# A change to a kernel

A Trainium2 kernel in Tile. Each change is traced through the code before it is run; then its result is given, and at the end why.

## The inputs

The reference program's inputs, by name, type and shape:

~~~text
L0_attn_a_batch: float32 [2, 2048, 256]
L0_attn_a_W_qkv: float32 [256, 768]
L0_attn_a_u_qkv: float32 [768]
L0_attn_a_sigma_qkv: float32 [1]
L0_attn_a_W_proj: float32 [256, 256]
L0_attn_a_u_proj: float32 [256]
L0_attn_a_sigma_proj: float32 [1]
L0_attn_b_W1: float32 [256, 256]
L0_attn_b_b1: float32 [256]
L0_attn_b_W2: float32 [16, 256]
L0_attn_b_b2: float32 [16]
L0_attn_b_W3: float32 [16, 256]
L0_attn_b_b3: float32 [16]
L0_attn_b_A: float32 [256, 16]
L0_ffn_gate_w: float32 [8, 256]
L0_ffn_gate_b: float32 [8]
L0_ffn_w1: float32 [8, 256, 256]
L0_ffn_b1: float32 [8, 256]
L0_ffn_w3: float32 [8, 256, 256]
L0_ffn_b3: float32 [8, 256]
L0_ffn_w2: float32 [8, 256, 256]
L0_ffn_b2: float32 [8, 256]
L0_ffn_ws1: float32 [512, 256]
L0_ffn_bs1: float32 [512]
L0_ffn_ws3: float32 [512, 256]
L0_ffn_bs3: float32 [512]
L0_ffn_ws2: float32 [256, 512]
L0_ffn_bs2: float32 [256]
~~~

## The kernel

This version passes the check below. Parts that the changes do not touch are left out, as marked.

~~~python
from contextlib import ExitStack
import concourse.bass as bass
import concourse.tile as tile
from concourse import mybir
from concourse._compat import with_exitstack
from concourse.masks import make_identity
F32 = mybir.dt.float32
BF16 = mybir.dt.bfloat16
I32 = mybir.dt.int32
AF = mybir.ActivationFunctionType
ALU = mybir.AluOpType
AX = mybir.AxisListType
PSUM = bass.MemoryType.PSUM
P = 128
D = 256
B = 2
N = 2048
H = 16
HD = 16
NG = 4
CH = 512
NB = CH // P
NCH = N // CH
TC = B * NCH
E = 8
TOPK = 2
SH = 512
NS = 16
NZ = D + 2 * NS
EPS = 1e-5
MASKED = -1e30
BLK = N // P
EB = (TOPK * N + E * (P - 1)) // P
WE = 3 * 2 * D
BE = 3 * D
XTS = 3
XNS = 4
FW = 8
WORDS = -(-EB // FW)
QTS = 6
KTS = NG * (NCH + 1)
LOW = -3e38
LAG = 3
# ... lines 44 to 67 left out
):
    nc = tc.nc
    const = ctx.enter_context(tc.tile_pool(name="const", bufs=1))
    small = ctx.enter_context(tc.tile_pool(name="small", bufs=3))
    X = []
    for c in range(TC):
        t = const.tile([P, NB, D], F32, tag=f"x{c}", name=f"x{c}")
        X.append(t)
    def load_x(c):
        return X[c], x[c * CH:(c + 1) * CH, :].rearrange("(n p) d -> p n d", p=P)
    for c in range(2):
        nc.sync.dma_start(*load_x(c))
    ident = const.tile([P, P], F32, tag="ident", name="ident")
    make_identity(nc, ident)
    nhalf = const.tile([P, NB], F32, tag="nhalf", name="nhalf")
    nc.gpsimd.memset(nhalf, -0.5)
    def stat_steps(xc, nm, halves=False):
        st = small.tile([P, NB, 6], F32, tag="lnst", name=f"lnst_{nm}")
        mv = small.tile([P, NB, 2], F32, tag="lnmv", name=f"lnmv_{nm}")
        ve = small.tile([P, NB], F32, tag="lnve", name=f"lnve_{nm}")
        rs = small.tile([P, NB], F32, tag="lnrs", name=f"lnrs_{nm}")
        for i in range(NB):
            nc.vector.bn_stats(st[:, i, :], xc[:, i, :])
            nc.vector.bn_aggr(mv[:, i, :], st[:, i, :])
            if i == 1 and halves:
                yield 1
        nc.vector.tensor_scalar_add(ve, mv[:, :, 1], EPS)
# ... lines 95 to 97 left out
    def norm_steps(xc, xn, nm, stats=None, eng=None):
        mv, rs = stats or (yield from stat_steps(xc, nm))
        for i in range(NB):
            (eng or nc.vector).tensor_scalar(
                xn[:, i, :], xc[:, i, :], mv[:, i, 0:1], rs[:, i:i + 1], ALU.subtract, ALU.mult
            )
        yield 1
    def flip_steps(xn, xT, bank, nm):
        for d in range(2):
            ps = bank(f"flip_{nm}_{d}")
            for i in range(NB):
                nc.tensor.transpose(
                    ps[:, i * P:(i + 1) * P], xn[:, i, d * P:(d + 1) * P], ident
                )
            nc.scalar.copy(xT[:, d, :], ps)
            yield 1
    XS = [tc.dram_tile([EB * P, D], F32, name=f"xs{b}") for b in range(B)]
    YS = [tc.dram_tile([EB * P, D], F32, name=f"ys{b}") for b in range(B)]
    with tc.tile_pool(name="aw", bufs=1) as aw, ExitStack() as aw_ctx:
        maskq = aw.tile([P, CH], F32, tag="maskq", name="maskq")
# ... lines 118 to 122 left out
        junk = aw.tile([P, CH], BF16, tag="junk", name="junk")
        zeros = aw.tile([P, D], F32, tag="zeros", name="zeros")
        nc.gpsimd.memset(zeros, 0.0)
        later = [load_x(c) for c in range(2, TC)]
        later += [
            (t.rearrange("(p r) d -> p r d", p=P)[:, r, :], zeros) for t in XS for r in range(EB)
        ]
        heads = ident.rearrange("p (j r) -> p j r", r=32)
        kbias = aw.tile([P, 1], F32, tag="kbias", name="kbias")
        nc.vector.reduce_sum(kbias, heads[:, :, HD], axis=AX.X)
        qsel = aw.tile([P, 1], F32, tag="qsel", name="qsel")
        nc.vector.reduce_sum(qsel, heads[:, :, 0:HD], axis=AX.XY)
        nc.vector.tensor_scalar(qsel, qsel, HD ** -0.5, None, ALU.mult)
        nmax = []
        for i in range(2):
            t = aw.tile([P, NB, 32], F32, tag=f"nmax{i}", name=f"nmax{i}")
            nc.gpsimd.memset(t, 0.0)
            nmax.append(t)
        KT = []
        for i in range(KTS):
            t = aw.tile([P, CH], F32, tag=f"kT{i}", name=f"kT{i}")
            KT.append(t)
        V = []
        for c in range(NCH):
            t = aw.tile([P, NB, H, 32], F32, tag=f"v{c}", name=f"v{c}")
            V.append(t)
        ptp = aw_ctx.enter_context(tc.tile_pool(name="ptp", bufs=6))
        def wide(nm):
            return ptp.tile([P, 2, CH], F32, tag="pt", name=nm).rearrange("p a n -> p (a n)")
        def load_w(w_d, u_d, s_d, cols, nm):
            w = aw.tile([P, 2, cols], F32, tag=f"w_{nm}", name=f"w_{nm}")
            nc.scalar.dma_start(w, w_d.rearrange("(c p) n -> p c n", p=P))
            if cols > D:
                u = wide(f"u_{nm}")[:, 0:cols]
            else:
                u = aw.tile([P, cols], F32, tag="u", name=f"u_{nm}")
            nc.scalar.dma_start(u, u_d.partition_broadcast(P))
            sp = aw.tile([P, 1], F32, tag=f"sp_{nm}", name=f"sp_{nm}")
            nc.scalar.dma_start(sp, s_d.rearrange("a b -> (a b)").partition_broadcast(P))
            return w, u, sp
        loaded = load_w(wqkv, uqkv, sqkv, 3 * D, "qkv")
        w_qkv = loaded[0]
        ones = aw.tile([P, P], F32, tag="ones", name="ones")
        nc.gpsimd.memset(ones, 1.0)
        def spectral(w, u, sp, cols, nm, bank):
            n = cols // P
            v = aw.tile([P, 2], F32, tag=f"v_{nm}", name=f"v_{nm}")
            for c in range(2):
                nc.vector.tensor_tensor_reduce(
                    wide(f"t_{nm}_{c}")[:, 0:cols], w[:, c, :], u, 1.0, 0.0, ALU.mult, ALU.add, v[:, c:c + 1]
                )
            ps = bank(f"psr_{nm}")
# ... lines 175 to 180 left out
            r = aw.tile([P, n], F32, tag=f"r_{nm}", name=f"r_{nm}")
            nc.vector.tensor_copy(r, ps[:, 0:n])
            s = aw.tile([P, 2], F32, tag=f"s_{nm}", name=f"s_{nm}")
# ... lines 184 to 189 left out
            f = aw.tile([P, 1], F32, tag=f"f_{nm}", name=f"f_{nm}")
            ru = aw.tile([P, 1], F32, tag=f"ru_{nm}", name=f"ru_{nm}")
# ... lines 192 to 198 left out
        with ExitStack() as ac:
            xnp = ac.enter_context(tc.tile_pool(name="xnp", bufs=1))
            xtp = ac.enter_context(tc.tile_pool(name="xtp", bufs=3))
            skp = ac.enter_context(tc.tile_pool(name="skp", bufs=2))
            qtp = ac.enter_context(tc.tile_pool(name="qtp", bufs=QTS))
            oap = ac.enter_context(tc.tile_pool(name="oap", bufs=2))
            otp = ac.enter_context(tc.tile_pool(name="otp", bufs=2))
            okp = ac.enter_context(tc.tile_pool(name="okp", bufs=1))
            ps_st = ac.enter_context(tc.tile_pool(name="ps_st", bufs=2, space=PSUM))
            ps_m = ac.enter_context(tc.tile_pool(name="ps_m", bufs=4, space=PSUM))
# ... lines 209 to 211 left out
            LAST = (1, 0)
            def bank(nm):
                return ps_m.tile([P, CH], F32, tag="mm", name=nm)
            def prepare(b, c, g):
                if g == 0:
                    xn = xnp.tile([P, NB, D], F32, tag="xn", name=f"xna_{b}_{c}")
                    yield from norm_steps(
                        X[b * NCH + c], xn, f"a{b}_{c}", stats.pop((b, c)), nc.gpsimd
                    )
                    t = xnT[b, c] = xtp.tile([P, 2, CH], F32, tag="xnT", name=f"xnTa_{b}_{c}")
# ... lines 222 to 229 left out
                qT[b, g, c] = qtp.tile(
                    [P, CH], F32, tag=f"qT{g}" if held else "qT", name=f"qT_{b}_{g}_{c}",
                    bufs=1 if held else QTS,
                )
                nc.scalar.activation(qT[b, g, c], ps, AF.Identity, scale=factors["q"])
                sk = skp.tile([P, CH], F32, tag="sk", name=f"sk_{b}_{g}_{c}")
# ... lines 236 to 244 left out
            def make_v(b, c, i):
# ... lines 246 to 253 left out
                nc.vector.tensor_scalar(
                    V[c][:, i:i + 2].rearrange("p n h r -> p (n h) r")[:, :, 0:HD],
                    ps.rearrange("p (n d) -> p n d", d=HD), factors["k"], None, ALU.mult,
                )
            class Maxima:
                def __init__(self, b, c, g):
                    self.unit, self.q = (b, c, g), qT[b, g, c]
                    self.part = small.tile(
                        [P, NB, 4, NCH], F32, tag="part", name=f"part_{b}_{g}_{c}"
                    )
                    self.full = [(kc, i) for kc in range(c) for i in range(NB)] + [(c, NB - 1)]
                    self.diag = [(c, i) for i in reversed(range(NB - 1))]
                    self.left = len(self.full) + len(self.diag)
                def pick(self, n):
                    self.left -= 1
                    for k, (_, i) in enumerate(self.diag):
                        if (i + 1) * P == n:
                            return self.diag.pop(k)
                    return self.full.pop(0) if self.full else self.diag.pop(0)
                def step(self, kc, i, j0):
                    b, c, g = self.unit
                    last = kc == c
                    n = (i + 1) * P if last else CH
                    pair = []
                    for j in range(j0, j0 + 2):
# ... lines 279 to 285 left out
                    for j, ps in pair:
                        m = self.part[:, i, j, kc:kc + 1]
                        if last:
                            nc.vector.tensor_tensor_reduce(
                                junk[:, :n], ps[:, :n], maskq[:, CH - n:], 1.0, LOW,
                                ALU.add, ALU.max, m,
                            )
                        else:
                            nc.vector.reduce_max(m, ps[:, :n], axis=AX.X)
            def shift(b, c, g, part, t):
                nc.vector.tensor_reduce(
                    t[:, :, 0:4], part[:, :, :, 0:c + 1], AX.X, ALU.max, negate=True
                )
                tt = small.tile([P, NB * 32], F32, tag="nmt", name=f"nmt_{b}_{g}_{c}", bufs=2)
                nc.vector.transpose(tt, t.rearrange("p n r -> p (n r)"))
                rows = qT[b, g, c][HD::32, :].rearrange("j (n a t) -> j n a t", a=4, t=32)
                for a in range(4):
                    nc.sync.dma_start(
                        rows[:, :, a, :],
                        tt[32 * a:32 * a + 4, :].rearrange("j (n t) -> j n t", t=32),
                    )
            acc = {}
            def softmaxes(b, c, g):
                q = qT[b, g, c]
                for n, kb in enumerate([*range(NB * c, NB * (c + 1)), *range(NB * c)]):
                    diag = kb >= NB * c
                    off = (kb - NB * c) * P if diag else 0
                    ks = slice((kb % NB) * P, (kb % NB + 1) * P)
                    k = kT[b, g, kb // NB]
                    pts = []
                    for h in range(2):
                        st = ps_st.tile([P, 2, CH], F32, tag="st", name=f"st_{b}_{g}_{c}_{kb}_{h}")
# ... lines 318 to 322 left out
                        pt = ptp.tile([P, 2, CH], F32, tag="pt", name=f"pt_{b}_{g}_{c}_{kb}_{h}")
# ... lines 324 to 332 left out
            def values(b, c, g, n, kb, off, pts):
# ... lines 334 to 339 left out
                if n == 0:
                    acc[b, c, g] = oap.tile([P, CH], F32, tag="oa", name=f"oa_{b}_{g}_{c}")
                    nc.scalar.copy(acc[b, c, g], o)
                else:
                    t = oap.tile([P, CH], F32, tag="op", name=f"op_{b}_{g}_{c}_{kb}", bufs=2)
                    nc.scalar.copy(t[:, off:], o[:, off:])
                    a = acc[b, c, g]
                    nc.gpsimd.tensor_tensor(a[:, off:], a[:, off:], t[:, off:], ALU.add)
            def finish(b, c, g):
                ot = acc.pop((b, c, g))
                ps = bank(f"pso_{b}_{g}_{c}")
                for i in range(NB):
                    nc.tensor.transpose(ps[:, i * P:(i + 1) * P], ot[:, i * P:(i + 1) * P], ident)
                pv = ps.rearrange("p (m r) -> p m r", r=32)
                rc = small.tile([P, NB * 4], F32, tag="rc", name=f"rc_{b}_{g}_{c}")
                nc.vector.reciprocal(rc, pv[:, :, HD])
                if g == 0:
                    otok[b, c] = okp.tile([P, NB, NG, 4 * HD], F32, tag="otok", name=f"otok_{b}_{c}")
                nc.vector.tensor_tensor(
                    otok[b, c][:, :, g, :].rearrange("p n (j d) -> p n j d", d=HD),
                    pv[:, :, 0:HD].rearrange("p (n j) d -> p n j d", j=4),
                    rc.rearrange("p (n j) -> p n j", j=4).unsqueeze(3).to_broadcast([P, NB, 4, HD]),
                    ALU.mult,
                )
            def project(b, c, i, box):
                if i not in box:
# ... lines 366 to 373 left out
                    box[i] = otp.tile([P, CH], F32, tag="oT", name=f"oT_{b}_{c}_{i}")
# ... lines 375 to 377 left out
                for k in range(2):
                    for d in range(2):
# ... lines 380 to 383 left out
                        )
                xs = X[b * NCH + c][:, i:i + 2, :].rearrange("p n d -> p (n d)")
                nc.vector.scalar_tensor_tensor(xs, pj, factors["p"], xs, ALU.mult, ALU.add)
            units = [(b, c, g) for b in range(B) for c in order[b] for g in range(NG)]
            def preparations(n):
                todo = [units[n + 1]] if n + 1 < len(units) else []
                todo = [u for u in todo if u[:2] != LAST]
                if units[n][:2] == (0, NCH - 1):
                    todo.append((*LAST, units[n][2]))
                return (
                    (s for u in todo for s in prepare(*u)),
                    sum(4 if u[2] == 0 else 1 for u in todo),
                )
            ahead = {}
            for n in range(len(units)):
                for u in ([units[n + 1]] if n + 1 < len(units) else []) + [
                    (*LAST, units[n][2])
                ] * (units[n][:2] == (0, NCH - 1)):
                    if u[2] == 0 and (u[:2] != LAST or n < NG * NCH):
                        ahead[n - 2] = u[:2]
            def statistics(b, c):
                stats[b, c] = yield from stat_steps(X[b * NCH + c], f"a{b}_{c}", True)
            def make_vs(b, c):
                todo = [(b, c, 0), (b, c, 2)] if (b, c) != LAST else []
                if b == LAST[0] and c == order[b][0]:
                    todo += [(*LAST, 0), (*LAST, 2)]
                for k, v in enumerate(todo):
                    after(k + 1, make_v, *v)
            tick = [0]
            due = []
            def after(k, fn, *args):
                due.append((tick[0] + k, fn, args))
            def proceed():
                tick[0] += 1
                now = [d for d in due if d[0] <= tick[0]]
                due[:] = [d for d in due if d[0] > tick[0]]
                for _, fn, args in now:
                    fn(*args)
            def count(c):
                return NB * (c + 1)
# ... lines 424 to 429 left out
            for _ in range(3):
                next(first)
            f = factors["k"] = spectral(*loaded, 3 * D, "qkv", bank)
            factors["q"] = aw.tile([P, 1], F32, tag="fq", name="fq")
# ... lines 434 to 440 left out
            coming, steps, stat = iter(()), 0, iter(())
            while na < len(units) or due or behind:
                cols, n_m = CH, CH
                run_a = na < len(units) and ready.get(na, tick[0] + 1) <= tick[0]
                run_m = nm < len(units) and nm - na < QTS - 1
                if run_a:
                    u = units[na]
                    if sm is None:
                        sm = softmaxes(*u)
                        left_a = count(u[1])
                        if u[2] == 0 and u[0] == 1:
                            make_vs(u[0], u[1])
                    done = count(u[1]) - left_a
                    cols = CH - done * P if done < NB else CH
                if run_m:
                    w = units[nm]
                    if mx is None:
                        for _ in coming:
                            pass
# ... lines 460 to 463 left out
                        if nm in ahead:
                            stat = statistics(*ahead[nm])
                        if w[2] == 0 and w[0] == 0:
                            after(mx.left - 1, make_v, w[0], w[1], 0)
                            after(mx.left, make_v, w[0], w[1], 2)
                    kc, i = mx.pick(cols)
                    n_m = (i + 1) * P if kc == w[1] else CH
                for h in range(2):
                    if run_a:
                        got = next(sm)
                    if run_m:
                        mx.step(kc, i, 2 - 2 * h)
                if behind:
                    values(*behind)
                    behind = None
                if run_a:
                    behind = (*u, *got)
                    left_a -= 1
                    if not left_a:
                        sm, na = None, na + 1
                        after(4, finish, *u)
# ... lines 485 to 488 left out
                if run_m:
                    small_set = n_m <= 256 or not run_a
                    if steps and (small_set or steps == 4 or mx.left <= steps + 1):
                        next(coming, None)
                        steps -= 1
                    elif small_set:
                        next(stat, None)
                    if nm == 1 and not mx.left:
                        factors["p"] = spectral(*loaded, D, "proj", bank)
                    if later:
                        nc.sync.dma_start(*later.pop(0))
                    if not mx.left:
                        shift(*w, mx.part, nmax[nm % 2])
                        ready[nm] = tick[0] + LAG
                        mx, nm = None, nm + 1
                proceed()
    fw = ctx.enter_context(tc.tile_pool(name="fw", bufs=1))
    cw = ctx.enter_context(tc.tile_pool(name="cw", bufs=1))
    ew = ctx.enter_context(tc.tile_pool(name="ew", bufs=3))
    rw = ctx.enter_context(tc.tile_pool(name="rw", bufs=2))
    ps_ab = ctx.enter_context(tc.tile_pool(name="ps_ab", bufs=4, space=PSUM))
    ps_y = ctx.enter_context(tc.tile_pool(name="ps_y", bufs=2, space=PSUM))
    ps_x = ctx.enter_context(tc.tile_pool(name="ps_x", bufs=2, space=PSUM))
    ctx.enter_context(tc.manual_schedule())
    def weight(src, shape, nm, eng):
        t = fw.tile(shape, F32, tag=nm, name=nm)
        eng.dma_start(t, src)
        return t
    def row(src, n, nm, eng):
        t = fw.tile([P, n], F32, tag=nm, name=nm)
        eng.dma_start(t, src.partition_broadcast(P))
        return t
# ... lines 521 to 526 left out
    bs2_s = row(bs2, D, "bs2", nc.sync)
    ws2_s = weight(ws2, [P, 4, D], "ws2", nc.sync)
    we_s = fw.tile([P, E * WE], F32, tag="we", name="we")
    for e in range(E):
# ... lines 531 to 534 left out
    before = fw.tile([P, E, E], F32, tag="before", name="before")
# ... lines 536 to 540 left out
    tri = fw.tile([P, P], BF16, tag="tri", name="tri")
# ... lines 542 to 546 left out
    one = fw.tile([P, P], BF16, tag="one", name="one")
    nc.gpsimd.memset(one, 1.0)
    level = fw.tile([P, TOPK, E], F32, tag="level", name="level")
# ... lines 550 to 552 left out
    zero = fw.tile([P, E * BLK], BF16, tag="zero", name="zero")
    nc.gpsimd.memset(zero, 0.0)
    fill = fw.tile([P, E, BLK], F32, tag="fill", name="fill")
    for k in range(BLK):
        nc.gpsimd.memset(fill[:, :, k:k + 1], float(P * k))
    slot_j = fw.tile([1, WORDS * FW, E], F32, tag="slot_j", name="slot_j")
    for j in range(WORDS * FW):
        nc.gpsimd.memset(slot_j[:, j, :], float(j))
    place = fw.tile([1, WORDS, FW], F32, tag="place", name="place")
    for j in range(FW):
        nc.gpsimd.memset(place[:, :, j:j + 1], float(8 ** j))
    between = fw.tile([1, 1], F32, tag="between", name="between")
    def side_bank(nm):
        return ps_x.tile([P, CH], F32, tag="px", name=nm)
    scores, picks, sel, slots, gates, words = {}, {}, {}, {}, {}, {}
    xhat, xhatT = {}, {}
    live, held = [0], [0]
    added, mixed, sorted_, placed, joined, ran = set(), set(), set(), set(), set(), set()
    def feature_major(nm):
        while live[0] >= XTS:
            yield None
        live[0] += 1
        return cw.tile([P, 2, CH], F32, tag="xT", name=f"xT_{nm}", bufs=XTS)
    def token_major(nm):
        while held[0] >= XNS:
            yield None
        held[0] += 1
        return cw.tile([P, NB, D], F32, tag="xn", name=f"xn_{nm}", bufs=XNS)
    def normed(xc, xn, nm):
        st = small.tile([P, NB, 6], F32, tag="lnst", name=f"lnst_{nm}")
        mv = small.tile([P, NB, 2], F32, tag="lnmv", name=f"lnmv_{nm}")
        ve = small.tile([P, NB], F32, tag="lnve", name=f"lnve_{nm}")
        rs = small.tile([P, NB], F32, tag="lnrs", name=f"lnrs_{nm}")
# ... lines 586 to 593 left out
        for i in range(NB):
            nc.vector.tensor_scalar(
                xn[:, i, :], xc[:, i, :], mv[:, i, 0:1], rs[:, i:i + 1], ALU.subtract, ALU.mult
            )
            if i % 2:
                yield (0.8, 0, 0, 0)
    def flipped(xn, xT, nm):
        for d in range(2):
            ps = side_bank(f"flip_{nm}_{d}")
            for i in range(NB):
                nc.tensor.transpose(
                    ps[:, i * P:(i + 1) * P], xn[:, i, d * P:(d + 1) * P], ident
                )
            nc.scalar.copy(xT[:, d, :], ps)
            yield (0, 0.6, 0.45, 0)
    def route(f, c):
        b, q = divmod(c, NCH)
        nm = f"{f}_{c}"
        while f == 1 and c not in mixed:
            yield None
        if q == 0:
            scores[f, b] = rw.tile([P, BLK, E], F32, tag="lg", name=f"lg_{f}_{b}", bufs=1)
            picks[f, b] = rw.tile([P, TOPK, BLK, E], F32, tag="pick", name=f"pick_{f}_{b}", bufs=1)
            sel[f, b] = rw.tile([P, E, BLK], BF16, tag="sel", name=f"sel_{f}_{b}", bufs=1)
# ... lines 618 to 621 left out
        nc.gpsimd.tensor_tensor(
            X[c], X[c], bs2_s.unsqueeze(1).to_broadcast([P, NB, D]), ALU.add
        )
        xT = yield from feature_major(f"f{nm}")
        yield from flipped(xn, xT, f"f{nm}")
        xhatT[f, c] = xT
        ps = side_bank(f"psl_{nm}")
# ... lines 629 to 635 left out
        nc.vector.tensor_tensor(
            lg, ps[:, :NB * E].rearrange("p (n e) -> p n e", e=E),
            gb_s.unsqueeze(1).to_broadcast([P, NB, E]), ALU.add,
        )
        yield (0.2, 0, 1.2, 0)
        ge = small.tile([P, NB, E, E], F32, tag="ge", name=f"ge_{nm}", bufs=2)
# ... lines 642 to 645 left out
        nc.vector.tensor_tensor(
            ge, ge, before.unsqueeze(1).to_broadcast([P, NB, E, E]), ALU.mult
        )
        yield (0.8, 0, 0, 0)
        up = small.tile([P, NB, E], F32, tag="rup", name=f"rup_{nm}", bufs=2)
        dn = small.tile([P, NB, E], F32, tag="rdn", name=f"rdn_{nm}", bufs=2)
# ... lines 652 to 661 left out
        nc.vector.tensor_tensor(
            sel[f, b][:, :, blk].rearrange("p e n -> p n e"), pk[:, 0, blk, :], pk[:, 1, blk, :],
            ALU.add,
        )
        yield (0.6, 0, 0, 0)
    def sort(f, b):
        nm = f"{f}_{b}"
        s = sel[f, b].rearrange("p e n -> p (e n)")
        run = rw.tile([P, E * BLK], BF16, tag="run", name=f"run_{nm}", bufs=1)
        nc.vector.tensor_tensor_scan(run, s, zero, 0.0, ALU.add, ALU.add)
        nc.vector.tensor_tensor(run, run, s, ALU.subtract)
        yield (0.8, 0, 0, 0)
        ps = side_bank(f"psr_{nm}")
# ... lines 675 to 681 left out
        u = rw.tile([P, E + 1], F32, tag="u", name=f"u_{nm}", bufs=1)
# ... lines 683 to 685 left out
        cnt = rw.tile([P, E], F32, tag="cnt", name=f"cnt_{nm}", bufs=1)
        nc.vector.tensor_tensor(cnt, u[:, 1:], u[:, 0:E], ALU.subtract)
        over = rw.tile([P, E, BLK], F32, tag="over", name=f"over_{nm}", bufs=1)
# ... lines 689 to 691 left out
        nbl = rw.tile([P, E], F32, tag="nbl", name=f"nbl_{nm}", bufs=1)
        nc.vector.reduce_sum(nbl, over, axis=AX.X)
        ex = rw.tile([P, E, E], F32, tag="ex", name=f"ex_{nm}", bufs=1)
        nc.vector.tensor_tensor(ex, before, nbl.unsqueeze(1).to_broadcast([P, E, E]), ALU.mult)
        yield (0.8, 0, 0, 0)
        base = rw.tile([P, E], F32, tag="base", name=f"base_{nm}", bufs=1)
        nc.vector.reduce_sum(base, ex, axis=AX.X)
        sh = rw.tile([P, E], F32, tag="sh", name=f"sh_{nm}", bufs=1)
        nc.vector.scalar_tensor_tensor(sh, base, float(P), u[:, 0:E], ALU.mult, ALU.subtract)
        pos = rw.tile([P, E, BLK], F32, tag="pos", name=f"pos_{nm}", bufs=1)
        nc.vector.tensor_tensor(
            pos, ps[:, 0:n].rearrange("p (e n) -> p e n", e=E),
            sh.unsqueeze(2).to_broadcast([P, E, BLK]), ALU.add,
        )
        yield (0.7, 0, 0, 0)
        at = rw.tile([P, TOPK, BLK], F32, tag="at", name=f"at_{nm}", bufs=1)
        pr = rw.tile([P, BLK, E], F32, tag="pr", name=f"pr_{nm}", bufs=1)
        slots[f, b] = rw.tile([P, TOPK, BLK], I32, tag="slot", name=f"slot_{nm}")
        for k in range(TOPK):
            nc.vector.tensor_tensor(
                pr, picks[f, b][:, k], pos.rearrange("p e n -> p n e"), ALU.mult
            )
            nc.vector.reduce_sum(at[:, k, :], pr, axis=AX.X)
        nc.vector.tensor_copy(slots[f, b], at)
        sorted_.add((f, b))
        yield (1.2, 0, 0, 0)
        nc.vector.tensor_tensor(base, base, nbl, ALU.add)
        past = rw.tile([1, WORDS * FW, E], F32, tag="past", name=f"past_{nm}", bufs=1)
        nc.vector.tensor_tensor(
            past, slot_j, base[0:1].unsqueeze(1).to_broadcast([1, WORDS * FW, E]), ALU.is_ge
        )
        who = rw.tile([1, WORDS, FW], F32, tag="who", name=f"who_{nm}", bufs=1)
        nc.vector.reduce_sum(who.rearrange("p w j -> p (w j)"), past, axis=AX.X)
        yield (1.0, 0, 0, 0)
        nc.vector.scalar_tensor_tensor(who, who, float(E - 1), place, ALU.min, ALU.mult)
        wf = rw.tile([1, WORDS], F32, tag="wf", name=f"wf_{nm}", bufs=1)
        nc.vector.reduce_sum(wf, who, axis=AX.X)
        words[f, b] = rw.tile([1, WORDS], I32, tag="words", name=f"words_{nm}")
        nc.vector.tensor_copy(words[f, b], wf)
        yield (0.5, 0, 0, 0)
    def weigh(f, b):
        nm = f"{f}_{b}"
        lg = scores[f, b]
        m = rw.tile([P, BLK], F32, tag="m", name=f"m_{nm}", bufs=1)
# ... lines 736 to 741 left out
        g = gates[f, b] = rw.tile([P, TOPK, BLK], F32, tag="gate", name=f"gate_{nm}")
        pr = rw.tile([P, BLK, E], F32, tag="prg", name=f"prg_{nm}", bufs=1)
        for k in range(TOPK):
            nc.vector.tensor_tensor(pr, picks[f, b][:, k], lg, ALU.mult)
            nc.vector.reduce_sum(g[:, k, :], pr, axis=AX.X)
        nc.vector.tensor_tensor(g, g, m.unsqueeze(1).to_broadcast([P, TOPK, BLK]), ALU.mult)
        yield (1.5, 0, 0, 0)
    def scatter(f, b):
        while (f, b) not in sorted_:
            yield None
        for c in range(NCH):
            for i in range(NB):
                for k in range(TOPK):
                    n = c * NB + i
                    ins = nc.gpsimd.indirect_dma_start(
                        out=XS[b], out_offset=bass.IndirectOffsetOnAxis(
                            ap=slots[f, b][:, k, n:n + 1], axis=0
                        ),
                        in_=xhat[f, b * NCH + c][:, i, :], in_offset=None,
                    )
                    tc.declare_no_dep(ins.ins, group=f"sc{f}_{b}", reason="the slots differ")
                    tc.add_to_no_dep_group(f"sc{f}_{b}", ins.ins)
                    nc.gpsimd.memset(between, 0.0)
                    yield (0, 0, 0, 1.35)
            held[0] -= 1
        for _ in range(2):
            yield (0, 0, 0, 1.0)
        placed.add((f, b))
    def combine(f, c):
        b, q = divmod(c, NCH)
        while (f, b) not in ran:
            yield None
        got = {}
        for i in range(NB + 2):
            if i < NB:
                n = q * NB + i
                for k in range(TOPK):
                    y = ew.tile([P, D], F32, tag="yg", name=f"yg_{f}_{c}_{i}_{k}", bufs=5)
                    nc.gpsimd.indirect_dma_start(
                        out=y, out_offset=None, in_=YS[b],
                        in_offset=bass.IndirectOffsetOnAxis(
                            ap=slots[f, b][:, k, n:n + 1], axis=0
                        ),
                    )
                    got[i, k] = y
                    yield (0, 0, 0, 1.3)
            elif q == NCH - 1:
                yield (0, 0, 0, 1.5)
            if i > 1:
                n = q * NB + i - 2
                for k in range(TOPK):
                    nc.vector.scalar_tensor_tensor(
                        X[c][:, i - 2, :], got.pop((i - 2, k)), gates[f, b][:, k, n:n + 1],
                        X[c][:, i - 2, :], ALU.mult, ALU.add,
                    )
                yield (0.85, 0, 0, 0)
        if f == 0:
            joined.add(c)
            return
        while (f, c) not in added:
            yield None
        nc.sync.dma_start(
            out[c * CH:(c + 1) * CH, :].rearrange("(n p) d -> p n d", p=P), X[c]
        )
    def mixer(c):
        while c not in joined or (0, c) not in added:
            yield None
        xc = X[c]
# ... lines 810 to 813 left out
        z = cw.tile([P, NB, NZ], F32, tag="z", name=f"z_{c}")
        for i in range(NB):
# ... lines 816 to 822 left out
            yield (0.5, 0, 1.0, 0)
        live[0] -= 1
        zz = z[:, :, 0:D]
        t = cw.tile([P, NB, D], F32, tag="spt", name=f"spt_{c}")
        u = cw.tile([P, NB, D], F32, tag="spu", name=f"spu_{c}")
# ... lines 828 to 833 left out
        bcm = small.tile([P, NB, NS], F32, tag="bcm", name=f"bcm_{c}", bufs=2)
        bc = small.tile([P, NB], F32, tag="bc", name=f"bc_{c}", bufs=2)
# ... lines 836 to 842 left out
        yield (0, 0, 0, 2.5)
        nc.vector.scalar_tensor_tensor(u, zz, 0.0, u, ALU.max, ALU.add)
        yield (1.2, 0, 0, 0)
        nc.gpsimd.tensor_tensor(xn, xn, u, ALU.mult)
        yield (0, 0, 0, 2.5)
        for i in range(NB):
            nc.vector.scalar_tensor_tensor(
                xc[:, i, :], xn[:, i, :], bc[:, i:i + 1], xc[:, i, :], ALU.mult, ALU.add
            )
            if i % 2:
                if i == NB - 1:
                    mixed.add(c)
                    held[0] -= 1
                yield (0.85, 0, 0, 0)
    def shared(f, c):
        nm = f"{f}_{c}"
        xT = xhatT.pop((f, c))
        h = []
        for i in range(4):
            cs = slice(i * P, (i + 1) * P)
            t = cw.tile([P, CH], F32, tag="hsh", name=f"hsh_{nm}_{i}", bufs=4)
            for w, side in ((ws1_s, 0), (ws3_s, 1)):
                ps = ps_ab.tile([P, CH], F32, tag="ab", name=f"s{side}_{nm}_{i}")
                for d in range(2):
                    nc.tensor.matmul(ps, w[:, d, cs], xT[:, d, :], start=d == 0, stop=d == 1)
                if not side:
                    nc.scalar.activation(t, ps, AF.Silu, bias=bs1_s[:, i:i + 1])
                    yield (0, 0.7, 1.72, 0)
                else:
                    nc.vector.scalar_tensor_tensor(
                        t, ps, bs3_s[:, i:i + 1], t, ALU.add, ALU.mult
                    )
                    if i == 3:
                        live[0] -= 1
                    yield (0.75, 0, 1.72, 0)
            h.append(t)
        ps = [
            ps_y.tile([P, 2, D], F32, tag="py", name=f"sy_{nm}_{i}") for i in range(NB // 2)
        ]
        for k in range(2):
            for d in range(4):
                for i in (k, k + 2):
                    nc.tensor.matmul(
                        ps[i // 2][:, k, :], h[d][:, i * P:(i + 1) * P], ws2_s[:, d, :],
                        start=d == 0, stop=d == 3,
                    )
                if k == 0 or d < 3:
                    yield (0, 0, 0.86, 0)
        for i in range(NB // 2):
            xs = X[c][:, 2 * i:2 * i + 2, :]
            nc.vector.tensor_add(xs, xs, ps[i])
        added.add((f, c))
        yield (1.4, 0, 0.86, 0)
    def routed(f, b):
        xs, turned, h, reg = {}, {}, {}, {}
        nm = f"{f}_{b}"
        ws = {
            e: [
                nc.values_load(
                    words[f, b][0:1, w:w + 1], engines=[e], min_val=0, max_val=8 ** FW - 1,
                    skip_runtime_bounds_check_because="words of eight experts",
                )
                for w in range(WORDS)
            ]
            for e in (mybir.EngineType.PE, mybir.EngineType.DVE)
        }
        def expert(j, eng):
            return (ws[eng][j // FW] >> (3 * (j % FW))) & (E - 1)
        def load(j):
            if j < EB:
                xs[j] = ew.tile([P, D], F32, tag="xs", name=f"xs_{nm}_{j}", bufs=4)
                nc.sync.dma_start(xs[j], XS[b][j * P:(j + 1) * P, :])
        def turn(i):
            halves = [t for t in ((h.pop(i, None), 0), (xs.pop(i + 3, None), 1)) if t[0] is not None]
            if not halves:
                return
            ps = ps_ab.tile([P, 2, D], F32, tag="ab", name=f"tr_{nm}_{i}")
            for t, k in halves:
                for d in range(2):
                    nc.tensor.transpose(
                        ps[:, k, d * P:(d + 1) * P], t[:, d * P:(d + 1) * P], ident
                    )
            turned[i] = ew.tile([P, 2, D], F32, tag="turned", name=f"turned_{nm}_{i}", bufs=3)
            a, z = halves[0][1], halves[-1][1] + 1
            nc.scalar.copy(turned[i][:, a:z, :], ps[:, a:z, :])
        def up(j):
            if j >= EB:
                return
            v = expert(j, mybir.EngineType.PE) * WE
            o = expert(j, mybir.EngineType.DVE) * BE
            ps = ps_ab.tile([P, CH], F32, tag="ab", name=f"eu_{nm}_{j}")
            t = turned[j - 3]
            for d in range(2):
                nc.tensor.matmul(
                    ps, t[:, 1, d * P:(d + 1) * P], we_s[:, bass.ds(v + d * CH, CH)],
                    start=d == 0, stop=d == 1,
                )
            a = ew.tile([P, CH], F32, tag="ea", name=f"ea_{nm}_{j}", bufs=2)
            nc.vector.tensor_add(a, ps, be_s[:, bass.ds(o, CH)])
            t = ew.tile([P, D], F32, tag="es", name=f"es_{nm}_{j}", bufs=2)
            nc.scalar.activation(t, a[:, 0:D], AF.Silu)
            h[j] = (t, a)
        def gate(j):
            if j < EB:
                t, a = h[j]
                nc.vector.tensor_tensor(t, t, a[:, D:], ALU.mult)
                h[j] = t
        def down(j):
            if j < 0:
                return
            v = expert(j, mybir.EngineType.PE) * WE
            o = expert(j, mybir.EngineType.DVE) * BE
            ps = ps_y.tile([P, CH], F32, tag="py", name=f"ed_{nm}_{j}")
            t = turned[j]
            for d in range(2):
                nc.tensor.matmul(
                    ps[:, 0:D], t[:, 0, d * P:(d + 1) * P],
                    we_s[:, bass.ds(v + 2 * CH + d * D, D)],
                    start=d == 0, stop=d == 1,
                )
            y = ew.tile([P, D], F32, tag="ey", name=f"ey_{nm}_{j}", bufs=2)
            nc.vector.tensor_add(y, ps[:, 0:D], be_s[:, bass.ds(o + CH, D)])
            nc.sync.dma_start(YS[b][j * P:(j + 1) * P, :], y)
        for j in range(4):
            load(j)
        yield (0, 0, 2.5, 0)
        for j in range(3):
            turn(j - 3)
            if j == 0:
                up(0)
                yield (0.7, 0.8, 1.9, 0)
        gate(0)
        yield (0.4, 0.9, 0.5, 0)
        for i in range(EB + 1):
            up(i + 1)
            yield (0.7, 0.45, 1.72, 0)
            down(i - 1)
            if i < EB:
                turn(i)
            load(i + 4)
            yield (0.4, 0.6, 1.3, 0)
            gate(i + 1)
            yield (0.42, 0, 0, 0)
        ran.add((f, b))
    rows = [(f, b) for f in range(2) for b in range(B)]
    def chunks(b):
        return range(b * NCH, (b + 1) * NCH)
    def routing():
        for f, b in rows:
            for c in chunks(b):
                yield from route(f, c)
            yield from sort(f, b)
            yield from weigh(f, b)
    def moving():
        yield from scatter(0, 0)
        yield from scatter(0, 1)
        for f, b in rows[:2]:
            for c in chunks(b):
                yield from combine(f, c)
            yield from scatter(1, b)
        for c in range(TC):
            yield from combine(1, c)
    def mixing():
        for c in range(TC):
            yield from mixer(c)
    LEAD = 1.6
    free = [0.0] * 4
    sides = [[0.0, routing(), None], [0.0, moving(), None], [0.0, mixing(), None]]
    def beside(idle):
        moved = True
        any_ = False
        while moved:
            moved = False
            for s in sorted(sides, key=lambda s: s[0]):
                now = free[2]
                if s[0] > now and not idle:
                    continue
                if not idle and any(free[e] > now + LEAD - 0.8 for e in (0, 1, 3)):
                    continue
                step = next(s[1], 0)
                if step == 0:
                    sides.remove(s)
                    moved = any_ = True
                    break
                if step is None:
                    continue
                start = max(now, s[0])
                end = start
                for e, t in enumerate(step):
                    if t:
                        free[e] = max(free[e], start if e != 2 else now) + t
                        end = max(end, free[e])
                s[0] = end + 0.3
                moved = any_ = True
                if idle:
                    free[2] = max(free[2], min(s[0] for s in sides))
                break
        return any_
    todo = list(rows)
    shares = [(f, c) for f in range(2) for c in range(TC)]
    current = shared_now = None
    while sides or todo or shares or current or shared_now:
        idle = not (shared_now or current)
        if shared_now is None:
            fit = [s for s in shares if s in xhatT]
            late = [s for s in shares if s[0] == 1]
            if fit and (
                live[0] >= XTS or not (current or (todo and todo[0] in placed))
            ):
                shares.remove(fit[0])
                shared_now = shared(*fit[0])
        if shared_now is None and current is None and todo and todo[0] in placed:
            current = routed(*todo.pop(0))
        main = shared_now or current
        if main is None:
            assert beside(True) or not sides
            continue
        step = next(main, None)
        if step is None:
            if main is shared_now:
                shared_now = None
            else:
                current = None
            continue
        free[2] += step[2]
        for e in (0, 1, 3):
            if step[e]:
                free[e] = max(free[e], free[2]) + step[e]
        beside(False)
def _laid_out(i):
    import numpy as np
    a = {k.removeprefix("L0_"): np.asarray(v) for k, v in i.items()}
    def rows(w):
        return w.reshape(w.shape[0] // P, P, w.shape[1]).transpose(1, 0, 2)
    def per_expert(w):
        wt = w.transpose(0, 2, 1)
        return wt.reshape(E, wt.shape[1] // P, P, wt.shape[2]).transpose(2, 0, 1, 3)
    w1, w3, w2 = (per_expert(a[f"ffn_{k}"]) for k in ("w1", "w3", "w2"))
    def joined(w):
        q, k, v = (w[..., i * D:(i + 1) * D] for i in range(3))
        qk = np.stack([t.reshape(*t.shape[:-1], H, HD) for t in (q, k)], axis=-2)
        return np.concatenate([qk.reshape(*w.shape[:-1], 2 * D), v], axis=-1)
# ... lines 1085 to 1107 left out
def kernel(**inputs):
# ... lines 1109 to 1113 left out
    for name, a in _laid_out(inputs).items():
        a = np.ascontiguousarray(a)
        arrays[f"in_{name}_dram"] = a
        args.append(
            nc.dram_tensor(
# ... lines 1119 to 1121 left out
    args.append(nc.dram_tensor("out_0_dram", (B * N, D), F32, kind="ExternalOutput").ap())
# ... lines 1123 to 1127 left out
~~~

## The check

Each version is built for the chip and then run in the instruction-level simulator with its race detector on. The run must end, and the outputs must be finite and agree with the reference within bounds. A version can fail by a data race, a semaphore race, a deadlock, NaN or inf, wrong values, a read of memory that it has not written, or a refusal by the build. The simulator fills memory that was never written with NaN and refuses most reads of bytes that still belong to an earlier tile. Tile gives a tile its slot at its first write; tiles of one tag take their slots in the order in which the code first writes them, while other ready work may be reordered; a deadlock over slots is found when the kernel is built.

## Change 1, to the kernel above

~~~diff
--- before.py
+++ after.py
@@ -772,11 +772,11 @@
         while (f, b) not in ran:
             yield None
         got = {}
-        for i in range(NB + 2):
+        for i in range(NB + 1):
             if i < NB:
                 n = q * NB + i
                 for k in range(TOPK):
-                    y = ew.tile([P, D], F32, tag="yg", name=f"yg_{f}_{c}_{i}_{k}", bufs=5)
+                    y = ew.tile([P, D], F32, tag="yg", name=f"yg_{f}_{c}_{i}_{k}", bufs=4)
                     nc.gpsimd.indirect_dma_start(
                         out=y, out_offset=None, in_=YS[b],
                         in_offset=bass.IndirectOffsetOnAxis(
@@ -785,14 +785,14 @@
                     )
                     got[i, k] = y
                     yield (0, 0, 0, 1.3)
-            elif q == NCH - 1:
-                yield (0, 0, 0, 1.5)
-            if i > 1:
-                n = q * NB + i - 2
+            else:
+                yield (0, 0, 0, 2.0)
+            if i > 0:
+                n = q * NB + i - 1
                 for k in range(TOPK):
                     nc.vector.scalar_tensor_tensor(
-                        X[c][:, i - 2, :], got.pop((i - 2, k)), gates[f, b][:, k, n:n + 1],
-                        X[c][:, i - 2, :], ALU.mult, ALU.add,
+                        X[c][:, i - 1, :], got.pop((i - 1, k)), gates[f, b][:, k, n:n + 1],
+                        X[c][:, i - 1, :], ALU.mult, ALU.add,
                     )
                 yield (0.85, 0, 0, 0)
         if f == 0:
@@ -909,11 +909,11 @@
         def expert(j, eng):
             return (ws[eng][j // FW] >> (3 * (j % FW))) & (E - 1)
         def load(j):
-            if j < EB:
+            if j < EB and j not in xs:
                 xs[j] = ew.tile([P, D], F32, tag="xs", name=f"xs_{nm}_{j}", bufs=4)
                 nc.sync.dma_start(xs[j], XS[b][j * P:(j + 1) * P, :])
         def turn(i):
-            halves = [t for t in ((h.pop(i, None), 0), (xs.pop(i + 3, None), 1)) if t[0] is not None]
+            halves = [t for t in ((h.pop(i, None), 0), (xs.pop(i + 4, None), 1)) if t[0] is not None]
             if not halves:
                 return
             ps = ps_ab.tile([P, 2, D], F32, tag="ab", name=f"tr_{nm}_{i}")
@@ -931,7 +931,7 @@
             v = expert(j, mybir.EngineType.PE) * WE
             o = expert(j, mybir.EngineType.DVE) * BE
             ps = ps_ab.tile([P, CH], F32, tag="ab", name=f"eu_{nm}_{j}")
-            t = turned[j - 3]
+            t = turned[j - 4]
             for d in range(2):
                 nc.tensor.matmul(
                     ps, t[:, 1, d * P:(d + 1) * P], we_s[:, bass.ds(v + d * CH, CH)],
@@ -939,7 +939,7 @@
                 )
             a = ew.tile([P, CH], F32, tag="ea", name=f"ea_{nm}_{j}", bufs=2)
             nc.vector.tensor_add(a, ps, be_s[:, bass.ds(o, CH)])
-            t = ew.tile([P, D], F32, tag="es", name=f"es_{nm}_{j}", bufs=2)
+            t = ew.tile([P, D], F32, tag="es", name=f"es_{nm}_{j}", bufs=3)
             nc.scalar.activation(t, a[:, 0:D], AF.Silu)
             h[j] = (t, a)
         def gate(j):
@@ -966,20 +966,22 @@
         for j in range(4):
             load(j)
         yield (0, 0, 2.5, 0)
-        for j in range(3):
-            turn(j - 3)
-            if j == 0:
+        for j in range(4):
+            turn(j - 4)
+            load(j + 4)
+            if j == 1:
+                yield (0, 0.8, 0.5, 0)
                 up(0)
-                yield (0.7, 0.8, 1.9, 0)
+                yield (0.7, 0.45, 1.72, 0)
+        yield (0.4, 0.9, 0.5, 0)
         gate(0)
-        yield (0.4, 0.9, 0.5, 0)
-        for i in range(EB + 1):
+        for i in range(EB + 2):
             up(i + 1)
             yield (0.7, 0.45, 1.72, 0)
-            down(i - 1)
-            if i < EB:
-                turn(i)
-            load(i + 4)
+            down(i - 2)
+            if i > 0:
+                turn(i - 1)
+            load(i + 7)
             yield (0.4, 0.6, 1.3, 0)
             gate(i + 1)
             yield (0.42, 0, 0, 0)
@@ -1040,29 +1042,25 @@
         return any_
     todo = list(rows)
     shares = [(f, c) for f in range(2) for c in range(TC)]
-    current = shared_now = None
-    while sides or todo or shares or current or shared_now:
-        idle = not (shared_now or current)
-        if shared_now is None:
+    mains = {}
+    turn_of = 0
+    while sides or todo or shares or mains:
+        if "share" not in mains:
             fit = [s for s in shares if s in xhatT]
-            late = [s for s in shares if s[0] == 1]
-            if fit and (
-                live[0] >= XTS or not (current or (todo and todo[0] in placed))
-            ):
+            wait = "experts" in mains or (todo and todo[0] in placed)
+            if fit and (live[0] >= XTS or not wait):
                 shares.remove(fit[0])
-                shared_now = shared(*fit[0])
-        if shared_now is None and current is None and todo and todo[0] in placed:
-            current = routed(*todo.pop(0))
-        main = shared_now or current
-        if main is None:
+                mains["share"] = shared(*fit[0])
+        if "experts" not in mains and todo and todo[0] in placed:
+            mains["experts"] = routed(*todo.pop(0))
+        if not mains:
             assert beside(True) or not sides
             continue
-        step = next(main, None)
+        name = sorted(mains)[turn_of % len(mains)]
+        turn_of += 1
+        step = next(mains[name], None)
         if step is None:
-            if main is shared_now:
-                shared_now = None
-            else:
-                current = None
+            del mains[name]
             continue
         free[2] += step[2]
         for e in (0, 1, 3):
~~~

### Trace

**Step 1. The diff by hunk.**
- `combine`: the lag drops from two trips to one, tag "yg" goes from 5 to 4 slots, and a yield moves.
- `load`: guarded by `j not in xs`.
- `turn`: pairs h[i] with xs[i+4].
- `up`: reads `turned[j - 4]`; tag "es" goes from 2 to 3 slots.
- `routed` body: four prologue turns, `up(0)` at j == 1, loop of EB + 2 trips, `down(i - 2)`, `turn(i - 1)`, `load(i + 7)`.
- Driver: `shared_now`/`current` become `mains`. Both generators may be live and are stepped alternately. Touches pools `ps_ab` (4 banks, "ab") and `ps_y` (2 banks, "py").

**Step 2. `combine`, four "yg" slots.** Trip 0 fills y00 and y01. Trip 1 fills y10 and y11 and then reads y00 and y01: four live. Trip 2 fills y20 and y21 into slots whose readers `scalar_tensor_tensor(... got.pop((i - 1, k)) ...)` are already in the code. Trip 3 is the same. Trip 4 (= NB) takes the `else`, and reads y30 and y31 with n = q·4 + 3. All four are then consumed before the next chunk's y00. Every `got` key is popped once and each n matches its `slots` index. `range(NB + 1)` closes it.

**Step 3. The xs ring, 4 slots.** EB = (4096 + 1016)//128 = 39. The prologue loads 0..3; at j = 0, `turn(-4)` pops xs[0] and then `load(4)` takes its slot; after j = 3, xs holds 4..7. At i = 0 there is no turn and `load(7)` runs with 7 still in xs. Does it load twice? `if j < EB and j not in xs` stops it. At i = 1, `turn(0)` pops 4 and `load(8)` follows. At i = 20, `turn(19)` pops 23 and `load(27)` follows, leaving 24..27. At i = 31, `load(38)` is the last; 38 is popped by `turn(34)` at i = 35. Never more than four live.

**Step 4. `turned`, 3 slots.** Prologue: turn(-4), turn(-3), then `up(0)` reads turned[-4], then turn(-2). turn(-1) is the fourth tile and needs the slot of turned[-4], whose only reader `up(0)` is already issued. At i = 0, `up(1)` reads turned[-3]. At i = 1, `up(2)` reads turned[-2] and turn(0) takes the slot of turned[-3]. In general turned[i] is written at trip i+1, read by `down(i)` at trip i+2 and by `up(i+4)` at trip i+3, before turn(i+3) at trip i+4. Three suffice. Half 1 of turned[i] holds xs[i+4], which is what `up(i+4)` reads as `t[:, 1, ...]`; half 0 holds h[i], which `down(i)` reads.

**Step 5. `h`, "es" and "ea".** `up(j)` is at trip j-1, `gate(j)` ends the same trip, and `turn(j)` is at trip j+1. At trip j+1, `up(j+2)` precedes `turn(j)`, so es j, j+1, j+2 are live: three, which equals the new count. "ea" j is last read by `gate(j)`, before `up(j+1)`, so two are ample. Last trips: i = 37 does up(38) and gate(38); i = 39 does turn(38); i = 40 does down(38), and turn(39) finds both pops None and returns. All 39 rows of YS blocks get written before `ran.add`. The space in `ew` is unchanged: one 1 KiB tile less, one more.

**Step 6. The driver.** `name = sorted(mains)[turn_of % len(mains)]` with both keys present alternates one step of "experts" and one of "share". In the earlier driver `main = shared_now or current` ran a share to its end before any further step of the experts. What is held open across a yield of either generator?

In `routed`, each "ab" tile is written and consumed inside one step (`turn`: transposes, then `scalar.copy`; `up`: matmuls, then `tensor_add`), and `down` likewise finishes its "py" tile with `nc.vector.tensor_add(y, ps[:, 0:D], ...)` in its step. In `shared`, the "ab" tiles are read by the activation or the `scalar_tensor_tensor` before the yield. Four banks of "ab" therefore cause no trouble.

**Step 7. "py" across the yields of `shared`.** `ps = [ps_y.tile([P, 2, D], ...) for i in range(NB // 2)]` makes two tiles of 2·256·4 = 2048 bytes, one bank each. `ps_y` has `bufs=2`. By hand:
- k = 0, d = 0: i = 0 writes ps[0], i = 2 writes ps[1]. Both slots are taken at this first step, followed by `yield (0, 0, 0.86, 0)`.
- k = 0, d = 1..3: three more yields; k = 1, d = 0..2: three more.
- k = 1, d = 3, then `nc.vector.tensor_add(xs, xs, ps[i])`: only here are both banks read for the last time.

That gives seven yields with both "py" slots held. With alternation, seven experts steps fall between. An experts trip has three yields, and `down(i - 2)` sits in one of them, so at least two calls of `down` land there in the body of the loop. Each makes `ps_y.tile([P, CH], ..., tag="py")`, a third tile, and its matmul is its first write.

That matmul needs a slot. The slot frees after the share's `tensor_add`, which needs the share's matmuls for k = 1, d = 3. Those come later in the code, on the same tensor engine, and `tc.manual_schedule()` is entered, its name pointing to code order. Under that order the blocked matmul stands ahead on the PE queue. The cycle is closed: `ed` waits for `tensor_add`, which waits for matmuls behind `ed`.

**Step 8. Are both generators ever live together?** Two entries exist. First, a share running when `todo[0] in placed` turns true: the new test `"experts" not in mains` no longer asks for `shared_now is None`. Second, with experts running, `live[0] >= XTS` (3) starts a share. `route` for (1, c) runs as chunks get mixed, while `routed(0, 1)` may be stepping for 124 yields; each routed chunk keeps one `live` until its share. `sort(1, 0)` needs four routed chunks against a limit of three, so at least one share must start before it. A share has 16 yields against 124 for the experts, so the seven-yield window would miss every `down` only at the ends of `routed`. The exact times depend on unprinted yields, but eight shares per f make an overlap close to sure.

**Step 9. Weighing.** The pipeline rewrite in `routed` and `combine` closes on its indices and slots. The driver hunk lets `down` ask for a "py" bank while a share holds both. The forecast is a slot deadlock found at the build, ahead of any simulated fault. The remaining doubt is whether the modelled timing could avoid every overlap.

Verdict before the run: it deadlocks (chance of passing: 5 in 100).

### Result

The version deadlocked.

~~~text
DeadlockException: Deadlock detected!
Tile ed_0_0_0_12724 (needed by I-12725, InstMatmult from kernel.py::958) is waiting for a slot of tag 'py' of pool 'ps_y' (bufs=2); all of that tag's slots are held by sy_0_4_0_12708, sy_0_4_1_12709.
If the tiles on a line above must be live at the same time, raise bufs= for their tag or give some of them another tag.
  line 1121, in kernel: with tile.TileContext(nc) as tc:
~~~

## Trying a fix

Step 7 found this: `sy_0_4_0` and `sy_0_4_1` hold both "py" slots when the matmul of `ed_0_0_0` needs one. The repair tried here supplies a third slot. `ps_ab`, whose printed tiles never cross a yield, can give up the bank, as all eight are taken.

~~~diff
--- before.py
+++ after.py
@@ -507,6 +507,6 @@
     ew = ctx.enter_context(tc.tile_pool(name="ew", bufs=3))
     rw = ctx.enter_context(tc.tile_pool(name="rw", bufs=2))
-    ps_ab = ctx.enter_context(tc.tile_pool(name="ps_ab", bufs=4, space=PSUM))
-    ps_y = ctx.enter_context(tc.tile_pool(name="ps_y", bufs=2, space=PSUM))
+    ps_ab = ctx.enter_context(tc.tile_pool(name="ps_ab", bufs=3, space=PSUM))
+    ps_y = ctx.enter_context(tc.tile_pool(name="ps_y", bufs=3, space=PSUM))
     ps_x = ctx.enter_context(tc.tile_pool(name="ps_x", bufs=2, space=PSUM))
     ctx.enter_context(tc.manual_schedule())
~~~

One share holds two "py" banks, and each `down` takes the third and ends its use in the same step, so three suffice. The total stays 3 + 3 + 2 = 8 banks. The new risk is the shorter "ab" ring, yet every printed "ab" tile is read before the next yield. A fault hidden behind the build, such as a race from the new interleaving, remains possible but looks unlikely. Chance of passing: 88 in 100.

The patched version passed the check.

The check passes, so the deadlock is gone and no fault hidden behind it showed; the patched version was not run on a chip. The patch cures the fault and keeps the alternation. It gives up one of four "ab" banks, so fewer tiles of that tag can overlap. The output loop of `shared` could be mended instead, by finishing one "py" tile before starting the next. No run tested the other hunks alone.

## Why change 1 failed

The deciding rule, from the code and the message, is that a first write gets no slot when every slot of its tag is held by a tile whose last access waits for work that stands behind that write in the manual order of the same engine. In the passing kernel, `main = shared_now or current` ran a share to its end before the experts continued, so no `down` fell between a share's first "py" write and its adds.

On a chip. The build stops while the instructions are being ordered, so no program exists and nothing reaches a chip.

The trace in hindsight. The forecast was right, by the true cause. Step 7 decided it, and its seven yields agree with the recount, 4 + 3.

Step 8 is false in "124 yields": the count is 1 + 2 + 1 before the loop and 41 × 3 = 123 in it, 127 together. The verdict does not depend on it.

Step 8 left open whether the two generators would overlap, since that rests partly on yields in left-out lines. The result settles it: share (0, 4) overlapped expert run (0, 0) at its first `down`. The patched version keeps the indices and slot counts that steps 2 to 5 traced.

To carry over. When a driver that ran one generator to its end before it stepped the other starts to alternate them, list for each shared pool tag the tiles a generator holds across a yield, and check that the other's next first write still finds a slot. Here two of two were held across seven yields.
